# A change to a kernel

A Trainium2 kernel in raw Bass. Each change is traced through the code before it is run; then its result is given, and at the end why.

## The inputs

From the reference program:

~~~python
kernel_name = 'mk_recurrent_d1_jaxref_r4_50f541'
~~~

The reference program's inputs, by name, type and shape:

~~~text
L0_attn_hidden_states: float32 [1, 2048, 1024]
L0_attn_W_in: float32 [4096, 1024]
L0_attn_conv_w: float32 [2048, 4]
L0_attn_conv_b: float32 [2048]
L0_attn_W_x: float32 [96, 2048]
L0_attn_W_dt: float32 [2048, 64]
L0_attn_b_dt: float32 [2048]
L0_attn_A_log: float32 [2048, 16]
L0_attn_D: float32 [2048]
L0_attn_W_out: float32 [1024, 2048]
L0_ffn_gate_q: int32 [2752, 1024]
L0_ffn_gate_scale: float32 [2752]
L0_ffn_gate_A: float32 [1024, 32]
L0_ffn_gate_B: float32 [32, 2752]
L0_ffn_up_q: int32 [2752, 1024]
L0_ffn_up_scale: float32 [2752]
L0_ffn_up_A: float32 [1024, 32]
L0_ffn_up_B: float32 [32, 2752]
L0_ffn_down_q: int32 [1024, 2752]
L0_ffn_down_scale: float32 [1024]
L0_ffn_down_A: float32 [2752, 32]
L0_ffn_down_B: float32 [32, 1024]
~~~

## The kernel

This version passes the check below. Parts that the changes do not touch are left out, as marked.

~~~python
from contextlib import ExitStack
import concourse.bass as bass
from concourse import mybir
F32 = mybir.dt.float32
F16 = mybir.dt.float16
I32 = mybir.dt.int32
ALU = mybir.AluOpType
ACT = mybir.ActivationFunctionType
AX = mybir.AxisListType
P = 128
L, H, DI, N, R, K, I, LR = 2048, 1024, 2048, 16, 64, 4, 2752, 32
T = 512
C = L // T
TT = L // P
TPC = T // P
HK = H // P
DT = DI // P
J = 4
G = DT // J
IT = -(-I // P)
IPAD = IT * P
S3 = R + 2 * N
WS = 256.0
Q_ZERO, Q_STEP, LR_SCALE = 7.5, 0.005, 0.02
UNITS = C
LEAD = 1
SEMAPHORES = (
# ... lines 28 to 34 stand in the diff
    "o_dbh o_dbl o_h0 o_h1 o_y0 o_y1 o_x o_ha o_hah o_hal o_pl o_pd o_po o_l o_f o_e o_out o_st "
).split()
EXTRA = 8
def mixer_kernel(nc, x, win, convw, convb, wx, wdt, bdt, alog, dskip, wout, gu_q, g_scale, u_scale,
                 lr_a, g_b, u_b, dq, d_scale, d_a, d_b, ident_in, out,
                 u_s, gs_s, dt_s, du_s, bt_s, h_s, y_s, s_s):
    whole = ExitStack()
    with whole:
# ... lines 43 to 46 left out
        semaphores = {name: whole.enter_context(nc.semaphore(name)) for name in SEMAPHORES}
        sem = semaphores.__getitem__
        def start_semaphores(eng, share):
            for name in SEMAPHORES[share::4]:
                eng.sem_inc(semaphores[name], LEAD)
# ... lines 52 to 64 left out
        ident = sb(whole, "ident", [P, P])
# ... lines 66 to 75 left out
        with ExitStack() as st:
# ... lines 77 to 85 left out
            n_x = [sem(f"n_x{b}") for b in range(2)]
# ... lines 87 to 89 left out
            with nc.Block() as block:
# ... lines 91 to 135 left out
                def _(pe):
                    pe.wait_ge(n_const, LEAD + 48)
                    for n in range(TT):
# ... lines 139 to 141 left out
                        for k in range(HK):
                            mm = pe.transpose(xtp[n % 3][:, k, :], xn[n % 2][:, k * P:(k + 1) * P], ident[:, :])
# ... lines 144 to 160 left out
        with proj:
# ... lines 162 to 166 left out
            sm = sb(proj, "sm", [P, TT, S3])
            main = [pb(proj, f"main{t}", [P, T]) for t in range(C)]
            four = pb(proj, "four", [P, C, T])
            with ExitStack() as st:
# ... lines 171 to 181 left out
                with nc.Block() as block:
# ... lines 183 to 255 left out
                    def _(pe):
                        def w_x(b, w):
                            pe.wait_ge(i_u, LEAD + w + 1)
                            for t in range(TT):
                                mm = pe.matmul(four[:, t // TPC, (t % TPC) * S3:(t % TPC + 1) * S3],
# ... lines 261 to 263 left out
                        def tile(b, w):
                            pe.wait_ge(i_lo, LEAD + w + 1)
                            for c in range(C):
# ... lines 267 to 270 left out
                                for k in range(HK):
# ... lines 272 to 277 left out
                                    mm = pe.matmul(main[c][:, :], lo, xh, start=False, stop=(k == HK - 1))
                                mm.then_inc(i_mm, 1)
                        pe.wait_ge(i_z, LEAD + 1)
                        for c in range(C):
                            mm = pe.matmul(four[:, c, :], zero[:, 0:P], zero[:, :], start=True, stop=False,
                                           skip_group_check=True)
                        mm.then_inc(i_ssm, 1)
# ... lines 285 to 294 left out
            with ExitStack() as st:
                sq = sb(st, "sq", [P, TT, S3])
                ms = sb(st, "ms", [P, 3, TT])
                araw = sb(st, "araw", [P, 2, HK, 3 * LR])
                ahi = sb(st, "ahi", [P, 2, HK, 3 * LR], F16)
                alo = sb(st, "alo", [P, 2, HK, 3 * LR], F16)
                braw = sb(st, "braw", [3 * LR, IPAD])
                (r_a, r_b, r_v, r_sm, r_tp, r_tb, r_st, r_ah, r_al, r_xa, r_xh, r_xl, r_bh, r_bl, r_sd) = (
                    sem(s) for s in ("r_a", "r_b", "r_v", "r_sm", "r_tp", "r_tb", "r_st", "r_ah", "r_al",
                                     "r_xa", "r_xh", "r_xl", "r_bh", "r_bl", "r_sd"))
                groups = ((0, R), (R, N), (R + N, N))
                with nc.Block() as block:
                    @block.sync
                    def _(sp):
                        for m in range(2):
                            for r in range(3):
                                sp.dma_start(araw[:, m, :, r * LR:(r + 1) * LR], lr_a[m]).then_inc(r_a, 16)
                        for m, src in enumerate((g_b, u_b)):
                            if m:
                                sp.wait_ge(r_bl, LEAD + 1)
                            for r in range(3):
                                sp.dma_start(braw[r * LR:(r + 1) * LR, :], src).then_inc(r_b, 16)
                        sp.wait_ge(r_tb, LEAD + C)
                        sp.dma_start(bt_s, tsb[R:R + N, :]).then_inc(r_st, 16)
                        sp.wait_ge(r_st, LEAD + 16)
                    @block.vector
                    def _(v):
                        v.tensor_tensor(sq[:, :, :], sm[:, :, :], sm[:, :, :], ALU.mult).then_inc(r_v, 1)
                        v.wait_ge(r_v, LEAD + 1)
                        for g, (o, n) in enumerate(groups):
                            v.reduce_sum(ms[:, g, :], sq[:, :, o:o + n], axis=AX.X).then_inc(r_v, 1)
                        v.wait_ge(r_v, LEAD + 4)
# ... lines 327 to 332 stand in the diff
                        v.wait_ge(r_v, LEAD + 8)
                        for g, (o, n) in enumerate(groups):
                            dst = cT[:, :, :] if g == 2 else sm[:, :, o:o + n]
# ... lines 336 to 346 stand in the diff
                                                   btab[2 * LR:3 * LR, m, :], ALU.mult, ALU.subtract
                                                   ).then_inc(r_bl, 1)
                        for q in range(2 * C):
                            m, c = divmod(q, C)
                            v.wait_ge(r_xh, LEAD + q + 1)
                            dst = xa[LR:2 * LR, m, c * T:(c + 1) * T]
# ... lines 353 to 364 stand in the diff
                        for c in range(C):
                            act.wait_ge(r_tp, LEAD + c + 1)
                            act.activation(tsb[:, c * T:(c + 1) * T], four[0:R + N, c, :], ACT.Copy
                                           ).then_inc(r_tb, 1)
                        for q in range(2 * C):
                            m, c = divmod(q, C)
                            act.wait_ge(r_xa, LEAD + q + 1)
                            act.activation(xa[:, m, c * T:(c + 1) * T], main[q % 4][0:3 * LR, :], ACT.Copy
# ... lines 373 to 386 stand in the diff
                            for k in range(HK):
                                for a, xx, z in ((ahi, xhi, 0), (ahi, xlo, 1), (alo, xhi, 2)):
                                    mm = pe.matmul(main[q % 4][0:3 * LR, :], a[:, m, k, :],
                                                   xx[:, k, c * T:(c + 1) * T],
                                                   start=(k == 0 and z == 0), stop=(k == HK - 1 and z == 2))
                            mm.then_inc(r_xa, 1)
            with ExitStack() as st:
                wd = sb(st, "wd", [R, 2, P])
# ... lines 395 to 398 left out
                du = sb(st, "du", [P, 2, L])
                g_w = [sem(f"g_w{b}") for b in range(2)]
                g_wd = [sem(f"g_wd{b}") for b in range(2)]
                g_sg = [sem(f"g_sg{b}") for b in range(2)]
                g_sd = [sem(f"g_sd{b}") for b in range(2)]
                g_u = [sem(f"g_u{b}") for b in range(2)]
                (g_const, g_hi, g_lo, g_mm, g_ev, g_e, g_g, g_pre, g_mx, g_ab, g_sp, g_dt, g_du) = (
                    sem(s) for s in ("g_const", "g_hi", "g_lo", "g_mm", "g_ev", "g_e", "g_g", "g_pre",
                                     "g_mx", "g_ab", "g_sp", "g_dt", "g_du"))
                with nc.Block() as block:
# ... lines 409 to 412 left out
                    def _(sp):
                        sp.dma_start(bd[:, :], bdt).then_inc(g_const, 16)
                        with sp.Fori(0, DT // 2) as i:
                            for b in range(2):
                                w = i * 2 + b
                                sp.wait_ge(g_mx, LEAD + w)
                                sp.dma_start(wd[:, b, :], wdt[w]).then_inc(g_wd[b], 16)
                                sp.wait_ge(g_lo, LEAD + w)
                                sp.dma_start(wraw[:, 1 - b, :], win[w + DT + 1]).then_inc(g_w[1 - b], 16)
                                sp.wait_ge(g_sd[b], LEAD + i * 32)
                                dst, src = du[:, b, :].rearrange("p (c t) -> p c t", c=C), \
                                    u_s[i // 2, :, :, (i % 2) * 2 + b, :].rearrange("c p t -> p c t")
                                sp.dma_start(dst, src).then_inc(g_u[b], 16)
                                sp.wait_ge(g_du, LEAD + w + 1)
                                sp.dma_start(*store(dt_s, i, b, mx[:, b, :])).then_inc(g_sd[b], 16)
                                sp.dma_start(*store(du_s, i, b, du[:, b, :])).then_inc(g_sd[b], 16)
# ... lines 429 to 431 left out
                    def _(act):
                        act.wait_ge(g_const, LEAD + 16)
# ... lines 434 to 484 left out
                    def _(pool):
                        with pool.Fori(0, DT // 2) as i:
                            for b in range(2):
                                w = i * 2 + b
                                pool.wait_ge(g_dt, LEAD + w + 1)
                                pool.wait_ge(g_u[b], LEAD + i * 16 + 16)
                                pool.tensor_tensor(du[:, b, :], mx[:, b, :], du[:, b, :], ALU.mult
                                                   ).then_inc(g_du, 1)
                    @block.tensor
                    def _(pe):
                        with pe.Fori(0, DT // 2) as i:
                            for b in range(2):
                                w = i * 2 + b
                                pe.wait_ge(g_wd[b], LEAD + i * 16 + 16)
                                pe.wait_ge(g_mx, LEAD + w)
                                for c in range(C):
                                    mm = pe.matmul(four[:, c, :], wd[:, b, :], tsb[0:R, c * T:(c + 1) * T],
                                                   start=True, stop=True)
                                mm.then_inc(g_pre, 1)
                                pe.wait_ge(g_lo, LEAD + w)
                                for c in range(C):
                                    if b == 0:
                                        pe.wait_ge(g_ev, LEAD + w * C)
                                    else:
                                        pe.wait_ge(g_ev, LEAD + (w - 1) * C + c + 1)
                                    for k in range(HK):
# ... lines 511 to 516 left out
                                        mm = pe.matmul(main[c][:, :], lo, xh, start=False, stop=(k == HK - 1))
                                    mm.then_inc(g_mm, 1)
        with ExitStack() as st:
            bb = sb(st, "bb", [P, N, T])
            dtb = sb(st, "dtb", [P, J, T])
            dub = sb(st, "dub", [P, J, T])
            inj = sb(st, "inj", [P, 2, J, T])
            decay = sb(st, "decay", [P, J, T])
            ysum = sb(st, "ysum", [P, TPC, T])
            us = sb(st, "us", [P, J * T])
            gs = sb(st, "gs", [P, J * T])
            carry = sb(st, "carry", [P, DT, N])
            gsc = sb(st, "gsc", [P, 2, IT])
            wq = sb(st, "wq", [P, 2, 512], I32)
            w16 = sb(st, "w16", [P, 2, 2 * HK * P], F16)
            ffb = sb(st, "ffb", [P, 4, T])
            lrt, gl, ul, ex = (ffb[:, a, :] for a in range(4))
            hh = sb(st, "hh", [P, 2, T], F16)
            turned = [pb(st, f"turned{t}", [P, T]) for t in range(TPC)]
            back = pb(st, "back", [P, T])
            bank = [pb(st, f"bank{m}", [P, T]) for m in range(2)]
            lrb = pb(st, "lrb", [P, T])
# ... lines 539 to 551 stand in the diff
            made = wq[:, :, :].bitcast(F32)
            t_raw, t_hi, t_lo, t_y, t_mm, t_ev, t_st = (sem("t_" + x) for x in "raw hi lo y mm ev st".split())
            def work(c, g):
                step = c * G + (g if isinstance(g, int) else 1)
                return "ff" if step < FF_STEPS else "split" if step < OUT_FROM else "out"
            def run_steps(step_fn, after_ff):
                for c in range(C):
                    ffs = min(max(FF_STEPS - c * G, 0), G)
                    loop = (1, G - 1)
# ... lines 561 to 564 left out
                    if c * G + ffs == FF_STEPS:
                        if ffs == G - 1:
                            after_ff()
                    if max(ffs, loop[0]) < loop[1]:
                        yield c, (max(ffs, loop[0]), loop[1]), False
                    step_fn(c, G - 1, ffs == G)
            def steps(eng, step_fn, after_ff=lambda: None):
# ... lines 572 to 591 stand in the diff
                    for m, src in enumerate((g_scale, u_scale)):
                        sp.dma_start(gsc[:, m, :], src).then_inc(s_const, 16)
                    for k in range(UNITS):
                        if k >= 2:
                            sp.wait_ge(s_conv, LEAD + k - 1)
                        sp.dma_start(wq[:, k % 2, :], gu_q[0, :, k * 512:(k + 1) * 512]).then_inc(s_wq[k % 2], 16)
                    def load_q(k):
                        sp.wait_ge(s_conv, LEAD + UNITS + k - 1)
                        sp.wait_ge(s_wq0, LEAD + 32 + k * 16)
                        sp.dma_start(wq[:, k % 2, :], gu_q[k // UNITS + 1, :, bass.ts(k % UNITS, 512)]
                                     ).then_inc(s_wq0, 16)
                    load_q(0)
                    def load_b(c, half):
                        n = slice(half * N // 2, (half + 1) * N // 2)
                        sp.dma_start(bb[:, n, :], bt_s[n, c * T:(c + 1) * T].partition_broadcast(P)
                                     ).then_inc(s_bb[half], 16)
                    def load_y(m):
# ... lines 609 to 611 left out
                        sp.dma_start(y_in[:, m % 2, :, :],
                                     y_s[m // (G * TPC) * G + m % G].rearrange("p (x t) -> p x t", t=T)[:, :, tok]
                                     ).then_inc(t_y, 16)
                    def store_made(tile):
                        sp.wait_ge(t_ev, LEAD + tile * 2 + 2)
                        sp.dma_start(s_s[tile], made.rearrange("p a t -> p (a t)")).then_inc(t_st, 16)
                    def store_y(step):
                        sp.wait_ge(s_parts, LEAD + step * J + J)
                        sp.dma_start(y_s[step], us16).then_inc(s_ys, 16)
                    def step_fn(c, g, ff):
                        step = c * G + g
# ... lines 623 to 634 stand in the diff
                            if work(c, g) == "split":
                                sp.wait_ge(t_lo, LEAD + pr)
                                sp.dma_start(ffb[:, :, :].rearrange("p (i a) t -> p i (a t)", i=2),
                                             wout[bass.ds(pr * 2, 2)].rearrange("i p h -> p i h")).then_inc(t_raw, 16)
                            if work(c, g) == "out":
                                m = (step - OUT_FROM) * (2 * G) + pr
                                sp.wait_ge(t_mm, LEAD + m)
                                load_y(m + 1)
                            if i is None:
                                return
                            k = i * UNITS + p
# ... lines 646 to 648 left out
                        def half():
                            if work(c, g) == "out":
                                store_made(step * 2 - OUT_FROM * 2)
                            if not first:
                                store_y(step - 1)
                                sp.wait_ge(s_ys, LEAD + step * 16)
                            sp.dma_start(us[:, :], u_s[g, c]).then_inc(s_us, 16)
                            sp.dma_start(gs[:, :], gs_s[g, c]).then_inc(s_gs, 16)
                            if isinstance(g, int) and g == G - 1 and c < C - 1:
                                sp.wait_ge(s_inj, LEAD + step * N + N // 2)
                                load_b(c + 1, 0)
# ... lines 660 to 672 stand in the diff
                    sp.wait_ge(t_st, LEAD + 16 * (TT // 2))
                    sp.wait_ge(t_y, LEAD + 16 * (TT // 2 * G + 1))
                @block.scalar
                def _(act):
                    act.wait_ge(s_const, LEAD + 32)
                    for m, half in enumerate((0.5, 1.0)):
                        act.activation(gsc[:, m, :], gsc[:, m, :], ACT.Copy, scale=half * Q_STEP).then_inc(s_gsc, 1)
                    for k in range(UNITS):
# ... lines 681 to 684 left out
                        act.wait_ge(s_h, LEAD + k + 1)
                        act.wait_ge(s_hs, LEAD + k * 16)
                        act.activation(hh[:, 0, :], ul[:, :], ACT.Copy).then_inc(s_hi, 1)
                    def y_high(step, j):
                        act.wait_ge(s_gate, LEAD + step * J + j + 1)
# ... lines 690 to 701 stand in the diff
                                    if i is not None and q == 1 and j == 0:
                                        low_rank(i * UNITS + p, 0)
                                        h_high(i * UNITS + p)
                                if i is not None:
                                    k = i * UNITS + p
                                    if q == 0:
                                        act.wait_ge(s_wq0, LEAD + k * 16 + 48)
                                        act.wait_ge(s_mm, LEAD + i * (2 * UNITS))
                                        act.activation(w16[:, (i + 1) % 2, bass.ts(p, 512)], wq[:, p % 2, :],
                                                       ACT.Copy, bias=-Q_ZERO).then_inc(s_conv, 1)
                                    else:
# ... lines 713 to 718 stand in the diff
                                    act.activation(wo_hi[:, bass.ds(pr * 2, 2), :].rearrange("p i h -> p (i h)"),
                                                   ffb[:, :, :].rearrange("p a t -> p (a t)"), ACT.Copy, scale=WS
                                                   ).then_inc(t_hi, 1)
                                act.wait_ge(s_scan, LEAD + slot * J + J + EXTRA)
                                act.activation(carry[:, bass.ds(g * J, J), bass.ds(pr * 2 + q, 1)],
                                               inj[:, q, :, T - 1:T], ACT.Copy).then_inc(s_carry, 1)
                                if i is not None and q == 1:
# ... lines 726 to 733 left out
                        def evacuate(tile):
                            if work(c, g) == "out":
                                act.wait_ge(t_mm, LEAD + tile * G + G)
# ... lines 737 to 747 left out
                def _(v):
                    v.memset(carry[:, :, :], 0.0).then_inc(s_carry, 1)
                    v.sem_inc(s_scan, EXTRA)
                    v.sem_inc(s_sum, J)
                    v.sem_inc(s_turn, TPC)
                    v.wait_ge(s_gsc, LEAD + 2)
                    v.wait_ge(s_carry, LEAD + 1)
                    def add_up(slot, c, n, first):
                        for t in range(TPC):
                            v.wait_ge(s_turn, LEAD + slot * TPC + t + 1 + TPC)
                            v.wait_ge(s_sum, LEAD + slot * TPC + t + 1)
                            if first:
                                v.tensor_scalar(ysum[:, t, :], turned[t][:, :],
                                                cT[:, c * TPC + t, n], None, ALU.mult).then_inc(s_sum, 1)
                            else:
                                v.scalar_tensor_tensor(ysum[:, t, :], turned[t][:, :],
                                                       cT[:, c * TPC + t, n], ysum[:, t, :],
                                                       ALU.mult, ALU.add).then_inc(s_sum, 1)
                    def d_u(step, g, j):
                        v.wait_ge(s_us, LEAD + step * 16 + 16)
                        v.wait_ge(s_yt, LEAD + step * J + j + 1)
                        v.scalar_tensor_tensor(us[:, j * T:(j + 1) * T], us[:, j * T:(j + 1) * T],
                                               dsk[:, bass.ds(g * J + j, 1)], back[:, :],
                                               ALU.mult, ALU.add).then_inc(s_yev, 1)
                    def step_fn(c, g, ff):
                        step = c * G + g
                        last = before(c, g)
                        def scan(slot, q, n, j):
                            v.wait_ge(s_dec, LEAD + slot * J + j + 1)
                            v.tensor_tensor_scan(inj[:, q, j, :], decay[:, j, :], inj[:, q, j, :],
                                                 carry[:, g * J + j, n], ALU.mult, ALU.add).then_inc(s_scan, 1)
                        def pair(pr, i, p, y):
                            first = isinstance(pr, int) and pr == 0
# ... lines 781 to 797 stand in the diff
                                    add_up(slot - 1, c, bass.ds(pr * 2 - 1, 1), False)
                                elif last:
                                    add_up(slot - 1, last[0], slice(N - 1, N), False)
                            if work(c, g) == "split":
                                v.wait_ge(t_hi, LEAD + pr + 1)
                                v.scalar_tensor_tensor(wo_lo[:, bass.ds(pr * 2, 2), :].rearrange("p i h -> p (i h)"),
                                                       ffb[:, :, :].rearrange("p a t -> p (a t)"), WS,
                                                       wo_hi[:, bass.ds(pr * 2, 2), :].rearrange("p i h -> p (i h)"),
                                                       ALU.mult, ALU.subtract).then_inc(t_lo, 1)
                            if i is not None:
                                v.wait_ge(s_lrt, LEAD + k * 2 + 2)
                                v.wait_ge(s_lo, LEAD + k + 1)
                                v.scalar_tensor_tensor(ul[:, :], bank[1][:, :], gsc[:, 1, bass.ds(i, 1)],
                                                       lrt[:, :], ALU.mult, ALU.add).then_inc(s_ul, 1)
                                v.wait_ge(s_ex, LEAD + k + 1)
                                v.scalar_tensor_tensor(gl[:, :], ex[:, :], 1.0, gl[:, :],
                                                       ALU.add, ALU.mult).then_inc(s_sg, 1)
# ... lines 815 to 820 left out
                def _(pool):
                    pool.memset(gl[:, :], 0.0).then_inc(s_ffz, 1)
                    pool.memset(ul[:, :], 0.0).then_inc(s_ffz, 1)
                    pool.wait_ge(s_ffz, LEAD + 2)
                    def h_product(k):
                        pool.wait_ge(s_sg, LEAD + k)
                        pool.tensor_tensor(ul[:, :], gl[:, :], ul[:, :], ALU.mult).then_inc(s_h, 1)
                    def h_low(k):
                        pool.wait_ge(s_hi, LEAD + k + 1)
                        pool.tensor_tensor(hh[:, 1, :], ul[:, :], hh[:, 0, :], ALU.subtract).then_inc(s_lo, 1)
                    def y_gate(step, j):
                        pool.wait_ge(s_yev, LEAD + step * J + j + 1)
                        pool.wait_ge(s_gs, LEAD + step * 16 + 16)
                        tok = bass.ds(j * T, T)
                        pool.tensor_tensor(gs[:, tok], us[:, tok], gs[:, tok], ALU.mult).then_inc(s_gate, 1)
                    def y_low(step, j):
                        pool.wait_ge(s_yhi, LEAD + step * J + j + 1)
                        pool.tensor_tensor(y_part(1, j), gs[:, bass.ds(j * T, T)], y_part(0, j), ALU.subtract
                                           ).then_inc(s_parts, 1)
# ... lines 840 to 862 stand in the diff
                            pool.wait_ge(s_bb[1], LEAD + c * 16 + 16)
                            pool.sem_inc(s_beat, 1)
                        pairs(pool, step, ff, before(c, g) is not None, pair, half)
                    def after_ff():
                        h_product(IT * UNITS)
                        h_low(IT * UNITS)
                    steps(pool, step_fn, after_ff)
                    for j in range(J):
                        y_gate(C * G - 1, j)
                        y_low(C * G - 1, j)
                @block.tensor
                def _(pe):
                    def y_back(step, j):
                        pe.wait_ge(s_sum, LEAD + step * (N * TPC) + N * TPC + J)
                        pe.wait_ge(s_yev, LEAD + step * J + j)
                        for t in range(TPC):
                            mm = pe.transpose(back[:, t * P:(t + 1) * P], ysum[:, t, j * P:(j + 1) * P],
                                              ident[:, :])
                        mm.then_inc(s_yt, 1)
                    def step_fn(c, g, ff):
                        step = c * G + g
                        def turn(slot, q, t):
                            pe.wait_ge(s_sum, LEAD + slot * TPC + t + 1)
                            for j in range(J):
                                mm = pe.transpose(turned[t][:, j * P:(j + 1) * P],
                                                  inj[:, q, j, t * P:(t + 1) * P], ident[:, :])
                            mm.then_inc(s_turn, 1)
                        def products(i, p, q, h0, h1):
                            for h in range(h0, h1):
                                w = w16[:, i % 2, (q * HK + h) * P:(q * HK + h + 1) * P]
                                pe.matmul(bank[q][:, :], w, xhi[:, h, bass.ts(p, T)],
                                          start=(h == 0), stop=False)
                                pe.matmul(bank[q][:, :], w, xlo[:, h, bass.ts(p, T)],
                                          start=False, stop=(h == HK - 1))
                        def low_rank(i, p, q):
                            pe.wait_ge(s_lrt, LEAD + (i * UNITS + p) * 2 + q)
                            pe.matmul(lrb[:, :], btab[:, q, bass.ts(i, P)], xa[:, q, bass.ts(p, T)],
                                      start=True, stop=True).then_inc(s_mm, 1)
                        def out_products(m, p, half):
                            for j in range(J):
# ... lines 903 to 916 stand in the diff
                                pe.wait_ge(t_y, LEAD + m * 16 + 16)
                                out_products(m, p, 0)
                            if i is not None:
                                k = i * UNITS + p
                                pe.wait_ge(s_conv, LEAD + i * UNITS + UNITS)
                                pe.wait_ge(s_gl, LEAD + k)
                                products(i, p, 0, 0, HK)
                                low_rank(i, p, 0)
                                pe.wait_ge(s_ul, LEAD + k)
# ... lines 926 to 939 stand in the diff
                            pe.wait_ge(s_scan, LEAD + slot * J + 2 * J + EXTRA)
                            for t in range(TPC):
                                turn(slot + 1, 1, t)
                        pairs(pe, step, ff, before(c, g) is not None, pair)
                    steps(pe, step_fn)
                    for j in range(J):
                        y_back(C * G - 1, j)
        upto_scan.close()
        with ExitStack() as st:
# ... lines 949 to 967 left out
            o_q = [sem(f"o_q{b}") for b in range(3)]
            (o_c, o_ds, o_s, o_m, o_dw, o_dah, o_dal, o_dbh, o_dbl, o_h0, o_h1, o_y0, o_y1, o_x, o_ha, o_hah, o_hal, o_pl,
             o_pd, o_po, o_l, o_f, o_e, o_out, o_st) = (sem("o_" + s) for s in (
# ... lines 971 to 975 left out
            with nc.Block() as block:
                @block.sync
                def _(sp):
# ... lines 979 to 1000 left out
                    def turn(k, b, more, with_y, made):
# ... lines 1002 to 1045 left out
                def _(v):
# ... lines 1047 to 1054 left out
                    def turn(t, made):
# ... lines 1056 to 1083 left out
                def _(pe):
                    def w_out(t, b, pair):
                        pe.wait_ge(o_y[b], LEAD + pair * (16 * G) + 16 * G)
                        pe.wait_ge(o_out, LEAD + t)
                        for half in range(2):
                            cols = slice(half * 512, half * 512 + 512)
                            for i in range(DT):
                                for z, (part, w) in enumerate(((0, wo_hi), (1, wo_hi), (0, wo_lo))):
                                    mm = pe.matmul(po[:, half, :], yc[:, b, i // J, i % J, part, :], w[:, i, cols],
                                                   start=(i == 0 and z == 0), stop=(i == DT - 1 and z == 2))
                        mm.then_inc(o_po, 1)
                    def turn(pair, b, made, first):
# ... lines 1096 to 1103 left out
                        for i in range(IT):
                            for z, (a, part) in enumerate(((da_hi, 0), (da_hi, 1), (da_lo, 0))):
                                mm = pe.matmul(pa[0:3 * LR, :], a[:, i, :], hc[:, b, i, part, :],
# ... lines 1107 to 1109 left out
                        for i in range(IT):
                            if first and i % QB == 0:
                                pe.wait_ge(o_dw, LEAD + i // QB + 1)
                            for half in range(2):
                                for part in range(2):
                                    mm = pe.matmul(pd[:, half, :], hc[:, b, i, part, :],
# ... lines 1116 to 1120 left out
                        for half in range(2):
                            mm = pe.matmul(pl[:, half, :], ha[:, :], db[:, half * 512:(half + 1) * 512],
# ... lines 1123 to 1189 left out
~~~

## The check

Each version is built for the chip and then run in the instruction-level simulator with its race detector on. The run must end, and the outputs must be finite and agree with the reference within bounds. A version can fail by a data race, a semaphore race, a deadlock, NaN or inf, wrong values, a read of memory that it has not written, or a refusal by the build. The simulator fills memory that was never written with NaN and refuses most reads of bytes that still belong to an earlier tile. The race detector takes semaphore waits and drains, with what follows from them, as order. Queue order serves between TensorE's matmuls and transposes, except in the row-tile case below; on another engine it does not order a compute instruction's write after an earlier compute instruction's read, whatever the distance. It also counts as data races, when nothing orders them, two engines on one PSUM bank and 32-partition quadrant, reads included; two matmuls from different row tiles of one tiling mode into one bank and quadrant; and two Pool instructions in which different Q7 cores both read or both write the same 16 partitions, the cores being counted from each operand's start partition. A wait on an engine's compute instruction covers its earlier compute instructions. Most reads of SBUF or PSUM bytes last written under another tensor's name are refused, padding included.

## Change 1, to the kernel above

~~~diff
--- before.py
+++ after.py
@@ -28,7 +28,7 @@
     "n_x0 n_x1 i_w0 i_w1 i_st0 i_st1 g_w0 g_w1 g_wd0 g_wd1 g_sg0 g_sg1 g_sd0 g_sd1 g_u0 g_u1  "
     "o_q0 o_q1 o_q2 n_const n_st n_ag n_rs n_xn n_tp n_hi n_lo n_a n_var n_sd n_beat i_const i_z i_hi i_lo i_mm i_ev "
     "i_cv i_e i_u i_ssm i_sm i_half r_a r_b r_v r_sm r_tp r_tb r_st r_ah r_al r_xa r_xh r_xl r_bh r_bl "
-    "r_sd g_const g_hi g_lo g_mm g_ev g_e g_g g_pre g_mx g_ab g_sp g_dt g_du s_const s_gsc s_bb0 s_bb1 s_ffz s_yhi s_dt s_du "
+    "r_sd g_const g_hi g_lo g_mm g_ev g_e g_g g_pre g_mx g_ab g_sp g_dt g_du s_const s_gsc s_bb0 s_bb1 s_ffz s_yhi s_inj_half s_dt0 s_dt1 s_du0 s_du1 "
     "s_us s_gs s_ys s_dec s_inj s_scan s_carry s_turn s_sum s_yt s_yev s_gate s_parts s_wq0 s_wq1 "
     "t_raw t_hi t_lo t_y t_mm t_ev t_st o_s o_m "
     "s_conv s_mm s_lrt s_gl s_ul s_ex s_sg s_h s_hi s_lo s_hs s_beat o_c o_ds o_dw o_dah o_dal "
@@ -327,6 +327,11 @@
                         for g, (o, n) in enumerate(groups):
                             v.tensor_scalar(ms[:, g, :], ms[:, g, :], 1.0 / n, 1e-6, ALU.mult, ALU.add
                                             ).then_inc(r_v, 1)
+                        v.wait_ge(r_ah, LEAD + 1)
+                        v.tensor_tensor(alo[:, :, :, :].rearrange("p a b c -> p (a b c)"),
+                                        araw[:, :, :, :].rearrange("p a b c -> p (a b c)"),
+                                        ahi[:, :, :, :].rearrange("p a b c -> p (a b c)"),
+                                        ALU.subtract).then_inc(r_al, 1)
                         v.wait_ge(r_v, LEAD + 7)
                         v.wait_ge(r_sd, LEAD + 1)
                         v.reciprocal(ms[:, :, :], ms[:, :, :]).then_inc(r_v, 1)
@@ -336,11 +341,6 @@
                             v.tensor_tensor(dst, sm[:, :, o:o + n],
                                             ms[:, g, :].unsqueeze(2).broadcast_to([P, TT, n]), ALU.mult
                                             ).then_inc(r_sm, 1)
-                        v.wait_ge(r_ah, LEAD + 1)
-                        v.tensor_tensor(alo[:, :, :, :].rearrange("p a b c -> p (a b c)"),
-                                        araw[:, :, :, :].rearrange("p a b c -> p (a b c)"),
-                                        ahi[:, :, :, :].rearrange("p a b c -> p (a b c)"),
-                                        ALU.subtract).then_inc(r_al, 1)
                         for m in range(2):
                             v.wait_ge(r_bh, LEAD + m + 1)
                             v.scalar_tensor_tensor(btab[2 * LR:3 * LR, m, :], braw[2 * LR:3 * LR, :], WS,
@@ -353,12 +353,12 @@
                             v.tensor_tensor(dst, main[q % 4][LR:2 * LR, :], dst, ALU.subtract).then_inc(r_xl, 1)
                     @block.scalar
                     def _(act):
-                        act.wait_ge(r_v, LEAD + 7)
-                        act.activation(ms[:, :, :], ms[:, :, :], ACT.Sqrt).then_inc(r_sd, 1)
                         act.wait_ge(r_a, LEAD + 96)
                         act.activation(ahi[:, :, :, :].rearrange("p a b c -> p (a b c)"),
                                        araw[:, :, :, :].rearrange("p a b c -> p (a b c)"),
                                        ACT.Copy).then_inc(r_ah, 1)
+                        act.wait_ge(r_v, LEAD + 7)
+                        act.activation(ms[:, :, :], ms[:, :, :], ACT.Sqrt).then_inc(r_sd, 1)
                         for m in range(2):
                             act.wait_ge(r_b, LEAD + 48 * (m + 1))
                             act.activation(btab[:, m, :], braw[:, :], ACT.Copy, scale=WS).then_inc(r_bh, 1)
@@ -373,14 +373,15 @@
                                            ).then_inc(r_xh, 1)
                     @block.tensor
                     def _(pe):
-                        pe.wait_ge(r_sm, LEAD + 2)
-                        for c in range(C):
-                            for t in range(TPC):
-                                mm = pe.transpose(four[0:R + N, c, t * P:(t + 1) * P],
-                                                  sm[:, c * TPC + t, 0:R + N], ident[:, :])
-                            mm.then_inc(r_tp, 1)
                         pe.wait_ge(r_al, LEAD + 1)
                         for q in range(2 * C):
+                            if q == 2:
+                                pe.wait_ge(r_sm, LEAD + 2)
+                                for c in range(C):
+                                    for t in range(TPC):
+                                        mm = pe.transpose(four[0:R + N, c, t * P:(t + 1) * P],
+                                                          sm[:, c * TPC + t, 0:R + N], ident[:, :])
+                                    mm.then_inc(r_tp, 1)
                             m, c = divmod(q, C)
                             if q >= 4:
                                 pe.wait_ge(r_xl, LEAD + q - 3)
@@ -539,13 +540,14 @@
             us16 = us[:, :].bitcast(F16)
             def y_part(part, j):
                 return us16[:, bass.ds(j * 2 * T + part * T, T)]
-            (s_const, s_gsc, s_bb0, s_bb1, s_ffz, s_yhi, s_dt, s_du, s_us, s_gs, s_ys, s_dec, s_inj, s_scan, s_carry, s_turn, s_sum,
+            (s_const, s_gsc, s_bb0, s_bb1, s_ffz, s_yhi, s_inj_half, s_us, s_gs, s_ys, s_dec, s_inj, s_scan, s_carry, s_turn, s_sum,
              s_yt, s_yev, s_gate, s_parts, s_wq0, s_wq1, s_conv, s_mm, s_lrt, s_gl, s_ul, s_ex, s_sg,
              s_h, s_hi, s_lo, s_hs, s_beat) = (sem("s_" + s) for s in (
-                "const gsc bb0 bb1 ffz yhi dt du us gs ys dec inj scan carry turn sum yt yev gate parts wq0 wq1 conv "
+                "const gsc bb0 bb1 ffz yhi inj_half us gs ys dec inj scan carry turn sum yt yev gate parts wq0 wq1 conv "
                 "mm lrt gl ul ex sg h hi lo hs beat").split())
             s_wq = [s_wq0, s_wq1]
             s_bb = [s_bb0, s_bb1]
+            s_dt, s_du = ([sem(f"s_{x}{b}") for b in range(2)] for x in ("dt", "du"))
             FF_STEPS = IT // 2
             OUT_FROM = FF_STEPS + 1
             y_in = w16[:, :, 0:2 * J * P].rearrange("p b (x t) -> p b x t", t=P)
@@ -572,20 +574,29 @@
                 for c, (a, b), ff in run_steps(step_fn, after_ff):
                     with eng.Fori(a, b) as g:
                         step_fn(c, g, ff)
+            def load_dt(eng, c, g):
+                for half in range(2):
+                    js = slice(half * J // 2, (half + 1) * J // 2)
+                    for dst, src, s_load in ((dub, du_s, s_du), (dtb, dt_s, s_dt)):
+                        eng.dma_start(dst[:, js, :], src[g, c, :, js, :]).then_inc(s_load[half], 16)
+            def after(c, g):
+                if isinstance(g, int) and g == G - 1:
+                    return (c + 1, 0) if c < C - 1 else None
+                return c, g + 1
             def before(c, g):
                 if isinstance(g, int) and g == 0:
                     return (c - 1, G - 1) if c else None
                 return c, g - 1
             def pairs(eng, step, ff, y, pair_fn, half=lambda: None):
                 assert FF_STEPS % G == G - 1
-                pair_fn(0, step * 2 if ff else None, 0, y)
-                with eng.Fori(1, UNITS) as p:
-                    pair_fn(p, step * 2 if ff else None, p, y)
-                half()
-                if not ff:
-                    pair_fn(UNITS, None, 0, False)
-                with eng.Fori(0 if ff else 1, UNITS) as p:
-                    pair_fn(p + UNITS, step * 2 + 1 if ff else None, p, False)
+                for h in range(2):
+                    i, y_of = step * 2 + h if ff else None, y and h == 0
+                    pair_fn(h * UNITS, i, 0, y_of)
+                    with eng.Fori(1, UNITS - 1) as p:
+                        pair_fn(p + h * UNITS, i, p, y_of)
+                    pair_fn((h + 1) * UNITS - 1, i, UNITS - 1, y_of)
+                    if h == 0:
+                        half()
             with nc.Block() as block:
                 @block.sync
                 def _(sp):
@@ -623,12 +634,9 @@
                         first = before(c, g) is None
                         if first:
                             load_b(0, 0)
-                        else:
-                            sp.wait_ge(s_inj, LEAD + step * N)
-                        sp.dma_start(dub[:, :, :], du_s[g, c]).then_inc(s_du, 16)
-                        if not first:
-                            sp.wait_ge(s_dec, LEAD + step * (N * J))
-                        sp.dma_start(dtb[:, :, :], dt_s[g, c]).then_inc(s_dt, 16)
+                            load_dt(sp, 0, 0)
+                        elif work(*before(c, g)) == "out":
+                            store_made(step * 2 - 1 - OUT_FROM * 2)
                         if isinstance(g, int) and g == 0:
                             load_b(c, 1)
                         def pair(pr, i, p, y):
@@ -660,13 +668,12 @@
                         pairs(sp, step, ff, not first, pair, half)
                         if work(c, g) == "split":
                             load_y(0)
-                        if work(c, g) == "out":
-                            store_made(step * 2 + 1 - OUT_FROM * 2)
                     def after_ff():
                         sp.wait_ge(s_wq0, LEAD + 48 + IT * UNITS * 16)
                         sp.wait_ge(s_lo, LEAD + IT * UNITS + 1)
                         sp.dma_start(h_s[IT * UNITS], hh[:, :, :]).then_inc(s_hs, 16)
                     steps(sp, step_fn, after_ff)
+                    store_made(TT // 2 - 1)
                     store_y(C * G - 1)
                     sp.wait_ge(s_ys, LEAD + 16 * C * G)
                     sp.wait_ge(s_hs, LEAD + 16 * (IT * UNITS + 1))
@@ -690,12 +697,14 @@
                         act.activation(y_part(0, j), gs[:, bass.ds(j * T, T)], ACT.Copy).then_inc(s_yhi, 1)
                     def step_fn(c, g, ff):
                         step = c * G + g
-                        act.wait_ge(s_dt, LEAD + step * 16 + 16)
                         def pair(pr, i, p, y):
+                            last = isinstance(pr, int) and pr == N // 2 - 1
                             for q in range(2):
                                 slot = step * N + pr * 2 + q
                                 for j in range(J):
                                     act.wait_ge(s_scan, LEAD + slot * J + j + EXTRA + 1 - J)
+                                    if q == 0 and j % 2 == 0 and isinstance(pr, int) and pr == 0:
+                                        act.wait_ge(s_dt[j // 2], LEAD + step * 16 + 16)
                                     act.activation(decay[:, j, :], dtb[:, j, :], ACT.Exp,
                                                    scale=aneg[:, g * J + j, bass.ds(pr * 2 + q, 1)]
                                                    ).then_inc(s_dec, 1)
@@ -713,6 +722,10 @@
                                         act.wait_ge(s_gl, LEAD + k + 1)
                                         act.wait_ge(s_sg, LEAD + k)
                                         act.activation(ex[:, :], gl[:, :], ACT.Tanh).then_inc(s_ex, 1)
+                                if last and q == 1 and after(c, g):
+                                    act.wait_ge(s_inj, LEAD + slot + 1)
+                                    act.wait_ge(s_dec, LEAD + slot * J + J)
+                                    load_dt(act, *after(c, g))
                                 if work(c, g) == "split" and q == 1:
                                     act.wait_ge(t_raw, LEAD + pr * 16 + 16)
                                     act.wait_ge(s_mm, LEAD + IT * UNITS * 2)
@@ -781,17 +794,24 @@
                             for q in range(2):
                                 slot = step * N + pr * 2 + q
                                 n = bass.ds(pr * 2 + q, 1)
-                                v.wait_ge(s_inj, LEAD + slot + 1)
+                                if not (first and q == 0):
+                                    v.wait_ge(s_inj, LEAD + slot + 1)
                                 for j in range(J):
+                                    if first and q == 0 and j == 0:
+                                        v.wait_ge(s_inj_half, LEAD + step + 1)
+                                    if first and q == 0 and j == J // 2:
+                                        v.wait_ge(s_inj, LEAD + slot + 1)
                                     scan(slot, q, n, j)
-                                    if first and q == 1 and last:
-                                        d_u(step - 1, last[1], j)
+                                    if first and q == 1 and last and j:
+                                        d_u(step - 1, last[1], j - 1)
                                     if i is not None and q == 1 and j == 1:
                                         k = i * UNITS + p
                                         v.wait_ge(s_lrt, LEAD + k * 2 + 1)
                                         v.wait_ge(s_h, LEAD + k + 1)
                                         v.scalar_tensor_tensor(gl[:, :], bank[0][:, :], gsc[:, 0, bass.ds(i, 1)],
                                                                lrt[:, :], ALU.mult, ALU.add).then_inc(s_gl, 1)
+                                if first and q == 1 and last:
+                                    d_u(step - 1, last[1], J - 1)
                                 if q == 1:
                                     add_up(slot - 1, c, bass.ds(pr * 2, 1), first)
                                 elif not first:
@@ -840,23 +860,28 @@
                     def step_fn(c, g, ff):
                         step = c * G + g
                         pool.wait_ge(s_bb[0], LEAD + c * 16 + 16)
-                        pool.wait_ge(s_du, LEAD + step * 16 + 16)
                         def pair(pr, i, p, y):
                             for q in range(2):
                                 slot = step * N + pr * 2 + q
                                 pool.wait_ge(s_turn, LEAD + slot * TPC)
                                 pool.wait_ge(s_carry, LEAD + slot)
-                                pool.tensor_tensor(inj[:, q, :, :], dub[:, :, :],
-                                                   bb[:, bass.ds(pr * 2 + q, 1), :].broadcast_to([P, J, T]),
-                                                   ALU.mult).then_inc(s_inj, 1)
-                                if y and q == 0 and not isinstance(pr, int):
-                                    y_low(step - 1, p - 1)
+                                halves = 2 if q == 0 and isinstance(pr, int) and pr == 0 else 1
+                                for h in range(halves):
+                                    if halves == 2:
+                                        pool.wait_ge(s_du[h], LEAD + step * 16 + 16)
+                                    js = slice(h * J // halves, (h + 1) * J // halves)
+                                    pool.tensor_tensor(inj[:, q, js, :], dub[:, js, :],
+                                                       bb[:, bass.ds(pr * 2 + q, 1), :].broadcast_to(
+                                                           [P, J // halves, T]), ALU.mult
+                                                       ).then_inc(s_inj if h == halves - 1 else s_inj_half, 1)
                             if i is not None:
                                 h_product(i * UNITS + p)
                             if y:
                                 y_gate(step - 1, p)
                             if i is not None:
                                 h_low(i * UNITS + p)
+                            if y and not (isinstance(p, int) and p == 0):
+                                y_low(step - 1, p - 1)
                         def half():
                             if before(c, g) is not None:
                                 y_low(step - 1, J - 1)
@@ -903,14 +928,14 @@
                                 for z, (part, w) in enumerate(((0, wo_hi), (1, wo_hi), (0, wo_lo))):
                                     mm = pe.matmul(bank[half][:, :], y_in[:, m % 2, j * 2 + part, :],
                                                    w[:, p * J + j, half * T:(half + 1) * T],
-                                                   start=(isinstance(p, int) and j == 0 and z == 0), stop=False,
+                                                   start=(isinstance(p, int) and p == 0 and j == 0 and z == 0), stop=False,
                                                    skip_group_check=True)
                             return mm
                         def pair(pr, i, p, y):
                             slot = step * N + pr * 2
                             if work(c, g) == "out":
                                 m = (step - OUT_FROM) * (2 * G) + pr
-                                if isinstance(p, int):
+                                if isinstance(p, int) and p == 0:
                                     pe.wait_ge(t_lo, LEAD + DT // 2)
                                     pe.wait_ge(s_ul, LEAD + IT * UNITS)
                                     pe.wait_ge(t_ev, LEAD + (step - OUT_FROM) * 4 + (2 if pr else 0))
@@ -926,14 +951,15 @@
                             pe.wait_ge(s_scan, LEAD + slot * J + J + EXTRA)
                             for t in range(TPC):
                                 turn(slot, 0, t)
-                                if i is not None:
+                                if i is not None and t < TPC - 1:
                                     products(i, p, 1, t, t + 1)
                             for j in range(J):
                                 if y and isinstance(pr, int) and pr == 0:
                                     y_back(step - 1, j)
                                 if i is not None:
-                                    products(i, p, 1, TPC + j, TPC + j + 1)
+                                    products(i, p, 1, TPC + j - 1, TPC + j)
                             if i is not None:
+                                products(i, p, 1, HK - 1, HK)
                                 low_rank(i, p, 1)
                             if work(c, g) == "out":
                                 out_products(m, p, 1).then_inc(t_mm, 1)
~~~

### Trace

1. Diff in order.
 - Names: `s_dt`, `s_du` become `s_dt0/1`, `s_du0/1`; `s_inj_half` is new.
 - r phase, vector and scalar: the `alo` subtract moves before the `r_v` +7 wait; the `ahi` copy moves before Sqrt.
 - r phase, tensor: the `four` transposes move to `q == 2`.
 - `load_dt`, `after`: `dub`/`dtb` load in J-halves.
 - `pairs`: two halves of int, loop, int.
 - sync: the waits on `s_inj` and `s_dec` at step start go; `store_made` moves to the next step's start.
 - scalar: waits on `s_dt[j // 2]`, and issues the next step's `load_dt` at pair 7.
 - vector: scan waits `s_inj_half` then `s_inj`; `d_u` lags by one j.
 - gpsimd: first slot's `inj` written in two halves; `y_low` moves.
 - tensor: `p == 0` tests; `products` split shifts by one h.

2. Constants: C = UNITS = 4, G = 4, J = 4, N = 16, IT = 22, FF_STEPS = 11, OUT_FROM = 12. Steps 0 to 10 are ff, 11 (c=2, g=3) is split, 12 to 15 are out. Semaphores grow by three; the list is below 256.

3. r phase. Can the new order block? ACT needs only `r_a` +96 for `ahi`; vector then needs `r_ah`, writes `alo`, and waits `r_v` +7 and `r_sd`, which ACT posts after `ahi`. PE needs `r_al`, runs q=0,1 in `main[0]`, `main[1]`, then waits `r_sm` +2, which comes from groups 0 and 1. ACT's `tsb` copies wait `r_tp`; PE reaches q=4 and its wait on `r_xl` only after posting them. Complete groups surround the transposes, and those write `four`, not `main`. No cycle and no unordered pair.

4. `load_dt`. `src[g, c, :, js, :]` fits the [G, C, P, J, T] layout used by the store. Step 0 is loaded by SP. Later, ACT at pair 7, q=1 waits `s_inj` LEAD+slot+1 and `s_dec` LEAD+slot*J+J. With slot = step*16+15 the first says Pool has finished all 16 slots' reads of `dub`, since each slot adds one to `s_inj` and the first half goes to `s_inj_half`; the second says ACT's own reads of `dtb` are complete. Each load semaphore gets 16 per step and the wait is LEAD+step*16+16, so one DMA per semaphore is in flight. The SP increments precede ACT's through those waits.

5. Can ACT's wait on `s_inj` hang? Pool's slot s needs `s_carry` LEAD+s, meaning carries through s-2 after the memset's one, and `s_turn` LEAD+s*TPC, meaning turns through s-2. ACT has issued carry s-1 by then, and PE's turn of s-2 ends pair 6. Pool's pair 6 tail needs `h_high` of pair 6, already issued. No cycle is found in the printed lines.

6. `inj` halves. Half 0 writes `inj[:, 0, 0:2]`; scans j=0,1 wait `s_inj_half` LEAD+step+1, scans j=2,3 wait `s_inj`. The halves share no bytes. All start at partition 0, so the Q7 core split matches. Closed.

7. `d_u`. At q=1, j=1: scan(1), d_u(0), then `gl`. PE's `y_back(j)` waits `s_yev` +j, so y_back(1) needs d_u(0), and scan(3) follows d_u(1). The `gl` wait on `s_h` is served by `h_product`, before `y_gate` on Pool. `y_low(p-1)` runs for p=1,2,3 and `half` adds the last. PE `products` covers h 0-2, 3-6 and 7, so all 8. The `p == 0` tests keep `start` off p=3. Closed.

8. `store_made`: at step 13, 13*2-1-24 = 1, as the old end of step 12; the tail stores tile 7. For symbolic g in c=3, `work` gives "out". Step 12 has a split predecessor and stores nothing at its start. Closed.

9. Now the removed block on sync: `sp.wait_ge(s_inj, LEAD + step * N)`. It guarded the `dub` load, but it also stood before `if isinstance(g, int) and g == 0: load_b(c, 1)`. That DMA overwrites `bb[:, 8:16, :]`. Pool reads these rows in slots 8 to 15 of the previous step through `bb[:, bass.ds(pr * 2 + q, 1), :]`. Does anything else on SP order the write after those reads?

10. c=1 and c=2 follow ff steps 3 and 7. The SP lines after `k = i * UNITS + p` are left out; if they wait on `s_lo` for pair 7, as `after_ff` does with `s_lo` for its own k, Pool's `h_low` follows both `inj` writes and covers the reads. These two cannot be settled from the print.

11. c=3 follows step 11, the split step. `half` there waits `s_inj` LEAD+11*16+8, covering slots 0 to 7, and loads half 0. In the second half each SP pair runs `sp.wait_ge(t_lo, LEAD + pr)`, loads `ffb`, and returns because `i is None`. At pr=7 the wait is t_lo ≥ LEAD+7, posted by vector's `wo_lo` of pair 6. That follows scans of slots 12 and 13, so Pool is proved done only to slot 13. Slots 14 and 15 (rows 14 and 15 of `bb`) are not covered.

12. After pair 7 SP runs `load_y(0)`, whose first lines are left out; its printed part reads old `y_s` rows into `y_in` and waits on nothing of Pool. Then step 12 starts: not first, `work(2, 3)` is "split" so no `store_made`, and `load_b(3, 1)` is issued at once. ACT does wait on `s_inj` of slot 15, but on its own queue, and SP waits on nothing ACT posts after it. So the DMA write of `bb[:, 14:16, :]` and Pool's reads in slots 14 and 15 are unordered. The Trainium skill states that engines are synchronized only through semaphores, so no queue order helps here.

13. Weighing: steps 3 to 8 close. Step 12 leaves a write-after-read on `bb` with no printed wait, on every schedule as far as the detector sees. The hidden head of `load_y` is the one place that could close it, and nothing in its purpose ties it to `inj`. The forecast is a data race; finite wrong values would be only its consequence.

Verdict before the run: it fails with a data race (chance of passing: 12 in 100).

### Result

The version failed with a data race.

~~~text
RaceCondition: Single-core race (core 0)
WRITE(bb) without proper synchronization with prior op READ(bb) which is Pool instruction #499, but this WRITE is only synchronized with Pool instructions through #498. The current op is SDMA packets on HWDGE queue of SP (qSPDynamicHW) engines 0,1,2,3,4,5,6,7,8,9,10,11,12,13,14,15 (#376 on engine 0).
Prior Instruction I-22510 :  PL TensorTensor wait:S[s_carry]>=191 out=[dt.float32@inj_set:[[4096, 128], [1, 2048]]] in=[dt.float32@dub_set:[[2048, 128], [1, 2048]], dt.float32@bb_set+7168:[[8192, 128], [0, 4], [1, 512]]] op=AluOpType.mult  update:S[s_inj]++1
Current Instruction I-3683 :  SP DMACopy out=[dt.float32@bb_set+4096:[[8192, 128], [512, 8], [1, 512]]] in=[dt.float32@bt_s_set+17920:[[0, 128], [2048, 8], [1, 512]]] queue=qSPDynamicHW mode=Copy oob_is_err=True cce_op=AluOpType.bypass single_packet=False ant_dge_precooked=True  update:S[s_bb1]+=16
~~~

## Trying a fix

Steps 11 and 12 found it: source offset 17920 = 8 * 2048 + 3 * 512 makes the SP write `load_b(3, 1)`, and Pool's `s_carry` >= 191 with `bb` offset 7168 is slot 190 reading row 14. SP lacks a wait covering that read.

~~~diff
--- before.py
+++ after.py
@@ -639,4 +639,6 @@
                             store_made(step * 2 - 1 - OUT_FROM * 2)
                         if isinstance(g, int) and g == 0:
+                            if not first:
+                                sp.wait_ge(s_inj, LEAD + step * N)
                             load_b(c, 1)
                         def pair(pr, i, p, y):
~~~

The count LEAD + step * N is reached only after the last slot of the previous step, so every read of the old rows 8 to 15 precedes the DMA, for c = 1, 2 and 3. Half-slot writes add to `s_inj_half` and leave the count true. Those Pool slots need nothing that SP issues later, so no new cycle is expected. The main risk is a hidden fault in steps 12 to 15, where `store_made` moved. Chance of passing: 87 in 100.

The patched version passed the check.

The run confirms that `sp.wait_ge(s_inj, LEAD + step * N)` cures the fault in the check; the patched version was not run on a chip. Row 15 is read in a step's last slot, so at c = 3 no smaller count of `s_inj` would do. It stands ahead of SP's later work at three chunk starts, and can hold it back at c = 3. The forecast's "Half-slot writes add to `s_inj_half`" fits only the first half: `s_inj if h == halves - 1` counts the second.

## Why change 1 failed

Before the change, `sp.wait_ge(s_inj, LEAD + step * N)` stood ahead of the `dub` load and so also ahead of `load_b(c, 1)`, which it protected without naming `bb`. The rule that decides the case is the Trainium skill's overview: the engines run in parallel and synchronize only through semaphores. A chip can be harmed: the DMA may replace rows 14 and 15 with the next chunk before Pool reads them (not run).

The trace in hindsight. Steps 11 and 12 decided it, and they hold: `t_lo` proves Pool only to slot 13, and the next `load_b` follows with no wait on Pool.

Steps 10 and 13 rested on left-out lines. The result settles the doubt over the head of `load_y`: it does not order Pool's slot 14. For c = 1 and c = 2, the one report falls on c = 3, so left-out SP lines may order those loads; the printed lines cannot settle whether the patch's wait is needed there.

The moved `load_dt`, the halved `inj` writes, the lagged `d_u` and the later `store_made` also stand in the patched version, and the check passes with them.

To carry over. When a wait is removed or moved, list every later access that relied on it, on that queue or through waits on that queue's later work. For each, check that some other order covers the earlier access it conflicts with, in each kind of step, including steps where other work and its waits are absent.
